# A change to a kernel

A Trainium2 kernel in raw Bass. Each change is traced through the code before it is run; then its result is given, and at the end why.

## The inputs

The reference program's inputs, by name, type and shape:

~~~text
x: float32 [64, 64, 512]
itok_B_0_6: int32 [64]
L0_cond_W: float32 [512, 512]
L0_cond_A: float32 [8, 16, 512]
L0_cond_Bm: float32 [8, 512, 16]
L0_cond_scalings: float32 [8]
L0_ffn_Wsh_up: float32 [2, 512, 256]
L0_ffn_Wsh_down: float32 [2, 256, 512]
L0_ffn_Wrt_up: float32 [16, 512, 256]
L0_ffn_Wrt_down: float32 [16, 256, 512]
L0_ffn_W_router: float32 [512, 16]
~~~

## The kernel

This version passes the check below. Parts that the changes do not touch are left out, as marked.

~~~python
from contextlib import ExitStack
import concourse.bass as bass
# ... lines 3 to 13 stand in the diff
HK = H // P
D = 256
DM = D // P
E_SH, E_RT = 2, 16
K_TOP = 2
# ... lines 19 to 21 left out
CHUNK = 256
NT = CHUNK // P
NB = CHUNK // S
NC = TOK // CHUNK
TT = TOK // P
EM = E_SH * DM
EARLY = 4
LATE = NC - EARLY
NJ = (TOK * K_TOP + E_RT * (P - 1)) // P
# ... lines 31 to 38 stand in the diff
            return ctx.enter_context(nc.sbuf_tensor(name, shape, dt))
        def sem(name):
            return ctx.enter_context(nc.semaphore(name))
        def sems(name, n=2):
            return [sem(f"{name}{s}") for s in range(n)]
        xc_dram = nc.dram_tensor("xc_dram", [TOK, H], F32, kind="Internal").ap()
# ... lines 45 to 61 stand in the diff
            for shape, dt in sizes:
# ... lines 63 to 76 stand in the diff
            return views
        wt, at_, bmt, wr = carve([((HK, H), F32), ((HK, AR), F32), ((H,), F32), ((HK, E_RT), F32)])
        ex, acc0, acc1, pref, past = carve([((TT, E_RT + 1), F32), ((TT, E_RT), F32), ((TT, E_RT), F32),
# ... lines 80 to 88 stand in the diff
        iota_p = sb("iota_p", [P, P], BF16)
        iota_j = sb("iota_j", [P, NJ])
        iota_e = sb("iota_e", [P, E_RT])
# ... lines 92 to 118 left out
        hi_f = sb("hi_f", [P, K_TOP, TT])
        lo_f = sb("lo_f", [P, K_TOP, TT])
        tile_e_f = sb("tile_e_f", [P, NJ])
# ... lines 122 to 127 stand in the diff
        XA, COND, XPOSE, LOGIT = bank[0], bank[1:3], bank[3:5], bank[5]
# ... lines 129 to 135 stand in the diff
        xa_ready, xam_ready = sem("xa_ready"), sem("xam_ready")
        cond_ready, rows_ready = sem("cond_ready"), sem("rows_ready")
        xpose_ready, condT_ready = sem("xpose_ready"), sem("condT_ready")
        rows_stored, condT_stored = sems("rows_stored"), sems("condT_stored")
        logit_ready, logit_copied, best_ready = sem("logit_ready"), sem("logit_copied"), sem("best_ready")
        place_found, top_ready = sem("place_found"), sem("top_ready")
        onehot_ready, prefix_ready = sem("onehot_ready"), sem("prefix_ready")
        shifted_ready, exp_ready = sem("shifted_ready"), sem("exp_ready")
# ... lines 144 to 150 stand in the diff
        r_up_ready, r_gelu_ready = sem("r_up_ready"), sem("r_gelu_ready")
        midT_psum, midT_ready = sem("midT_psum"), sem("midT_ready")
        r_dn_ready, rrow_ready = sem("r_dn_ready"), sem("rrow_ready")
        rrow_stored = sems("rrow_stored")
        c_idx_first, c_idx_ready = sem("c_idx_first"), sem("c_idx_ready")
        c_s_loaded, c_r_loaded = sems("c_s_loaded"), sems("c_r_loaded")
        c_half, c_ready, c_stored = sem("c_half"), sem("c_ready"), sems("c_stored")
        block = ctx.enter_context(nc.Block())
        def flat(ap):
            return ap.rearrange("p k t -> p (k t)")
        def chunk_rows(dram, c):
            return dram[bass.ds(c * CHUNK, CHUNK), :].rearrange("(t p) h -> p t h", p=P)
        def chunk_T(dram, c):
# ... lines 164 to 170 stand in the diff
                sp.dma_start(dst, src).then_inc(w_cond, 16)
            sp.dma_start(sc_col[:], scal).then_inc(w_cond, 16)
# ... lines 173 to 184 stand in the diff
                sp.wait_ge(rows_ready, NT * c + NT)
# ... lines 186 to 214 stand in the diff
            with sp.Fori(0, NJ // 2) as i:
                for s in range(2):
                    j = 2 * i + s
                    sp.wait_ge(rrow_ready, j + 1)
                    sp.dma_start(tile_rows(r_dram, j), rrow[s]).then_inc(rrow_stored[s], 16)
            def sum_loads(k, first=False):
                for s in range(2):
                    n = 2 * k + s
                    if not first:
                        sp.wait_ge(c_stored[s], 16 * k)
                    sp.dma_start(c_s[s], tile_rows(s_dram, n)).then_inc(c_s_loaded[s], 16)
            def sum_stores(k):
                for s in range(2):
                    n = 2 * k + s
                    sp.wait_ge(c_ready, n + 1)
                    sp.dma_start(tile_rows(out, n), c_s[s]).then_inc(c_stored[s], 16)
            def late_chunk(i, s, more, first=False):
                k = 2 * i + s - EARLY
                sp.wait_ge(rows_stored[s], 16 * (A_HALF + i - EARLY // 2 + 1))
                sum_loads(k, first)
                shared_chunk(i, s, more)
                sum_stores(k)
            sp.wait_ge(xgT_psum, NJ)
            for s in range(2):
                late_chunk(EARLY // 2, s, True, first=(s == 0))
            with sp.Fori(EARLY // 2 + 1, A_HALF - 1) as i:
# ... lines 241 to 247 stand in the diff
                sum_stores(k)
            for s in range(2):
                sp.wait_ge(c_stored[s], 16 * NC)
        @block.gpsimd
        def _(pool):
# ... lines 253 to 262 left out
            nc.gpsimd.memset(lower[:], 1.0).then_inc(masks, 1)
            pool.wait_ge(masks, 3)
            nc.gpsimd.affine_select(out=ident[:], in_=ident[:], compare_op=ALU.not_equal, fill=1.0, base=0,
# ... lines 266 to 279 stand in the diff
            def gather(i, s, first):
                j = 2 * i + s
                copied = idx_first if first else idx_ready
                if not first:
                    pool.wait_ge(xgT_psum, j - 1)
                nc.gpsimd.tensor_copy(slot_idx[s][:], tok[:, bass.ds(j, 1)]).then_inc(copied, 1)
# ... lines 286 to 316 left out
            with pool.Fori(EARLY // 2 + 1, A_HALF) as i:
                for s in range(2):
                    gather_back(2 * i + s - EARLY, False)
                    add_x(i, s)
            for k in range(LATE, NC):
# ... lines 322 to 387 stand in the diff
            def link(ins):
                steps[0] += 1
                ins.then_inc(v_step, 1)
                dve.wait_ge(v_step, steps[0])
            dve.wait_ge(w_cond, 6 * 16)
# ... lines 393 to 397 left out
            def mask_xa(c, s):
                dve.wait_ge(xa_ready, c + 1)
                nc.vector.tensor_tensor(
                    xam[s][:].rearrange("p (b t) -> p b t", b=NB), XA[:, 0:CHUNK].rearrange("p (b t) -> p b t", b=NB),
                    mask[:, bass.ds(c * NB, NB)].unsqueeze(2).to_broadcast([P, NB, S]), ALU.mult,
                ).then_inc(xam_ready, 1)
            def cond_T(c, i, s, first=False):
                if not first:
                    dve.wait_ge(condT_stored[s], 16 * i)
                for t in range(NT):
                    dve.wait_ge(xpose_ready, NT * c + t + 1)
                    nc.vector.tensor_copy(hid[s][:, :, t * P:(t + 1) * P],
                                          XPOSE[t][:].rearrange("p (k t) -> p k t", k=HK)).then_inc(condT_ready, 1)
            def top(c, s):
                dve.wait_ge(logit_ready, c + 1)
                nc.vector.tensor_copy(lg_c[s][:], LOGIT[:, 0:NT * E_RT].rearrange("p (t e) -> p t e", t=NT)).then_inc(logit_copied, 1)
                dve.wait_ge(logit_copied, c + 1)
                nc.vector.tensor_copy(lg[:, bass.ds(c * NT, NT), :], lg_c[s][:])
                for t in range(NT):
                    nc.vector.max(best_c[s][:, t, :], lg_c[s][:, t, :]).then_inc(best_ready, 1)
                dve.wait_ge(best_ready, c * NT + NT)
                nc.vector.tensor_copy(best[:, bass.ds(c * NT, NT), :], best_c[s][:, :, 0:K_TOP])
                for t in range(NT):
                    nc.vector.max_index(best_i_c[s][:, t, :], best_c[s][:, t, :], lg_c[s][:, t, :]).then_inc(place_found, 1)
# ... lines 422 to 446 stand in the diff
                                    ALU.subtract).then_inc(shifted_ready, 1)
            for r in range(K_TOP):
# ... lines 449 to 454 stand in the diff
            link(nc.vector.tensor_tensor(gate[:, 1, :], gate[:, 0, :], ex[:, :, E_RT], ALU.mult))
            dve.wait_ge(prefix_ready, 1)
            link(nc.vector.tensor_copy(acc0, TOT[:].rearrange("p (t e) -> p t e", t=TT)))
            src, dst, d = acc0, acc1, 1
            while d < TT:
                nc.vector.tensor_copy(dst[:, 0:d, :], src[:, 0:d, :])
                link(nc.vector.tensor_tensor(dst[:, d:, :], src[:, d:, :], src[:, :TT - d, :], ALU.add))
                src, dst, d = dst, src, 2 * d
# ... lines 463 to 488 left out
            for g in range(NG):
# ... lines 490 to 498 left out
                nc.vector.tensor_scalar(in_val[s][:, :, 1, :], in_tile[s], part_f[:], None,
                                        ALU.mult).then_inc(place_ready, 1)
# ... lines 501 to 531 stand in the diff
            def cond_products(c, i, s, first=False):
                pe.wait_ge(act_loaded[s], 16 * (i + 1))
                if not first:
                    pe.wait_ge(xam_ready, c)
                for k in range(HK):
                    last = mm(XA[:, 0:CHUNK], at_[:, k, :], act_in[s][:, k, :], start=(k == 0), stop=(k == HK - 1))
                last.then_inc(xa_ready, 1)
                for t in range(NT):
                    if not first:
                        pe.wait_ge(rows_ready, NT * c - NT + t + 1)
                    for k in range(HK):
                        last = mm(COND[t][:], act_in[s][:, k, t * P:(t + 1) * P], wt[:, k, :], start=(k == 0), stop=False)
# ... lines 544 to 575 left out
            with pe.Fori(1, A_HALF) as i:
                cond_step(2 * i, i, 0)
# ... lines 578 to 583 stand in the diff
                mm(TOT[:], ones[:], oh_sum[:].rearrange("p t e -> p (t e)"), start=True, stop=True).then_inc(prefix_ready, 1)
            def inversion_products(g):
                pe.wait_ge(place_ready, g + 1)
                for n in range(GRP):
                    last = mm(INV[:, 0:2 * NJ], in_part[g % 2][:, n, :], in_val[g % 2][:, n, :, :].rearrange("p a j -> p (a j)"),
                              start=(g == 0 and n == 0), stop=(g == NG - 1 and n == GRP - 1))
# ... lines 590 to 615 stand in the diff
            shared_up(0, 1)
            shared_down(0, 0, first=True)
# ... lines 618 to 630 left out
            def r_transpose_x(j, i, s, first=False):
# ... lines 632 to 634 left out
                for k in range(HK):
                    last = nc.tensor.transpose(R_XT[s][:, k * P:(k + 1) * P], xg[s][:, k * P:(k + 1) * P], ident[:])
                last.then_inc(xgT_psum, 1)
            def r_up(j, s, first=False):
                e = pe.value_load(tile_e[0:1, bass.ds(j, 1)], min_val=0, max_val=E_RT - 1)
                pe.wait_ge(xgT_ready, j + 1)
# ... lines 641 to 648 stand in the diff
                if not first:
                    pe.wait_ge(midT_ready, j - 1)
                for m in range(DM):
                    last = nc.tensor.transpose(R_MT[s][:, m * P:(m + 1) * P], mid[s][:, m * P:(m + 1) * P], ident[:])
                last.then_inc(midT_psum, 1)
            def r_down(j, s, first=False):
                e = pe.value_load(tile_e[0:1, bass.ds(j, 1)], min_val=0, max_val=E_RT - 1)
                pe.wait_ge(midT_ready, j + 1)
# ... lines 657 to 666 stand in the diff
            r_up(0, 0, first=True)
            r_transpose_x(1, 0, 1, first=True)
# ... lines 669 to 701 left out
def kernel(x, itok_B_0_6, L0_cond_W, L0_cond_A, L0_cond_Bm, L0_cond_scalings, L0_ffn_Wsh_up, L0_ffn_Wsh_down,
# ... lines 703 to 706 left out
    def blocks(w, e, k, n):
        return np.ascontiguousarray(np.asarray(w).reshape(e, k, P, n).transpose(2, 0, 1, 3))
    x = np.asarray(x)
    a = np.asarray(L0_cond_A).reshape(AR, H)
    arrays = {
        "xT": np.ascontiguousarray(x.reshape(NC, CHUNK, HK, P).transpose(0, 3, 2, 1)).reshape(NC, P, HK * CHUNK),
        "x_rows": np.ascontiguousarray(x.reshape(TOK, H)),
        "idx": np.asarray(itok_B_0_6),
        "WT": blocks(np.asarray(L0_cond_W).T, 1, HK, H)[:, 0],
# ... lines 716 to 725 stand in the diff
    nc = bacc.Bacc("TRN2", target_bir_lowering=False, num_devices=1)
    args = [nc.dram_tensor(name, v.shape, mybir.dt.from_np(v.dtype), kind="ExternalInput").ap()
# ... lines 728 to 732 left out
~~~

## The check

Each version is built for the chip and then run in the instruction-level simulator with its race detector on. The run must end, and the outputs must be finite and agree with the reference within bounds. A version can fail by a data race, a semaphore race, a deadlock, NaN or inf, wrong values, a read of memory that it has not written, or a refusal by the build. The simulator fills memory that was never written with NaN and refuses most reads of bytes that still belong to an earlier tile.

## Change 1, to the kernel above

~~~diff
--- before.py
+++ after.py
@@ -3,11 +3,13 @@
 from concourse import mybir
 F32 = mybir.dt.float32
 BF16 = mybir.dt.bfloat16
+F16 = mybir.dt.float16
 I32 = mybir.dt.int32
 U32 = mybir.dt.uint32
 ALU = mybir.AluOpType
 ACT = mybir.ActivationFunctionType
 AX_X = mybir.AxisListType.X
+RMAX = bass.bass_isa.ReduceOp.max
 P = 128
 B, S, H = 64, 64, 512
 TOK = B * S
@@ -31,8 +33,19 @@
 NJ += NJ % 2
 GRP = 8
 NG = TT // GRP * K_TOP
-assert EARLY == 4 and NC % 2 == 0 and NC == E_RT and EM == HK and NG == 2 * EARLY
-def adaln_moe_kernel(nc, xT, x_rows, idx, WT, AT, BmT, scal, sh_up, sh_dn, rt_up, rt_dn, w_r, out):
+WU, WD = HK * D, DM * H
+UP_HI, UP_LO, DN_HI, DN_LO = 0, WU, 2 * WU, 2 * WU + WD
+WE = 2 * (WU + WD)
+SPLITS = 2 * (E_RT + 1)
+A_HALF = NC // 2
+SCALED = SH_UP, SH_DN, RT_UP, RT_DN, C_EARLY, C_ALL = range(6)
+SH_FIRST, SH_REST, ROUTED = range(3)
+EXP_ONE = 1 << 23
+TOP = 14
+BIAS = 127
+HEAD = 2 * (TOP + 1) + H.bit_length() - 1 - (TOP + 1)
+assert EARLY == 4 and EARLY <= A_HALF and NC % 4 == 0 and NC == E_RT and EM == HK and NG == 2 * EARLY
+def adaln_moe_kernel(nc, xT, x_rows, idx, WT, AT, BmT, scal, sh_up, sh_dn, rt_w, w_r, out):
     ctx = ExitStack()
     with ctx:
         def sb(name, shape, dt=F32):
@@ -45,17 +58,22 @@
         xcT_dram = nc.dram_tensor("xcT_dram", [NC, P, HK * CHUNK], F32, kind="Internal").ap()
         s_dram = nc.dram_tensor("s_dram", [TOK, H], F32, kind="Internal").ap()
         r_dram = nc.dram_tensor("r_dram", [NJ * P, H], F32, kind="Internal").ap()
-        shu = sb("shu", [P, E_SH, HK, D])
-        shd = sb("shd", [P, E_SH, DM, H])
-        rtu = sb("rtu", [P, E_RT, HK, D])
-        rtd = sb("rtd", [P, E_RT, DM, H])
+        shw = sb("shw", [P, E_SH, WE], F16)
+        rtw = sb("rtw", [P, E_RT + 1, WE], F16)
+        def arrived(e):
+            return rtw[:, bass.ds(e, 1), :].rearrange("p a n -> p (a n)").bitcast(F32)
+        spare = rtw[:, E_RT, :].bitcast(F32)
+        condT_in = spare[:, 0:HK * CHUNK]
+        xres = spare[:, HK * CHUNK:].rearrange("p (t h) -> p t h", t=NT)
         act_in = [sb(f"act_in{s}", [P, HK, CHUNK]) for s in range(2)]
         rows = [sb(f"rows{s}", [P, NT, H]) for s in range(2)]
         hid = [sb(f"hid{s}", [P, HK, CHUNK]) for s in range(2)]
         xam = [sb(f"xam{s}", [P, CHUNK]) for s in range(2)]
-        xres = [sb(f"xres{s}", [P, NT, H]) for s in range(2)]
-        mid = [sb(f"mid{s}", [P, D]) for s in range(2)]
-        midT = [sb(f"midT{s}", [P, DM, P]) for s in range(2)]
+        actT = [v[:].rearrange("p k t -> p (k t)").bitcast(F16).rearrange("p (a k t) -> p a k t", a=2, k=HK) for v in act_in]
+        hidT = [v[:].rearrange("p k t -> p (k t)").bitcast(F16).rearrange("p (a k t) -> p a k t", a=2, k=EM) for v in hid]
+        tmp = sb("tmp", [P, EM * CHUNK])
+        mid = [tmp[:, s * D:(s + 1) * D] for s in range(2)]
+        midT = [tmp[:, (2 + s) * D:(3 + s) * D].bitcast(F16).rearrange("p (a m t) -> p a m t", a=2, m=DM) for s in range(2)]
         region = sb("region", [P, HK * H + HK * AR + H + HK * E_RT])
         def carve(sizes):
             at, views = 0, []
@@ -63,14 +81,14 @@
                 n = 1
                 for d in shape:
                     n *= d
-                words = n * (2 if dt is BF16 else 4) // 4
+                words = n * (4 if dt is F32 else 2) // 4
                 v = region[:, at:at + words]
                 at += words
                 if dt is not F32:
                     v = v.bitcast(dt)
                 if len(shape) == 2:
                     v = v.rearrange("p (a b) -> p a b", a=shape[0])
-                elif len(shape) == 3:
+                if len(shape) == 3:
                     v = v.rearrange("p (a b c) -> p a b c", a=shape[0], b=shape[1])
                 views.append(v)
             assert at <= HK * H + HK * AR + H + HK * E_RT
@@ -80,9 +98,9 @@
                                             ((TT, E_RT), F32), ((NJ, E_RT), BF16)])
         inv_bufs = carve([((GRP, P), BF16), ((GRP, NJ), BF16), ((GRP, 2, NJ), BF16)] * 2)
         in_part, in_tile, in_val = inv_bufs[0::3], inv_bufs[1::3], inv_bufs[2::3]
-        routed_bufs = carve([((H,), F32), ((HK, P), F32), ((H,), F32)] * 2)
+        routed_bufs = carve([((H,), F32), ((2, HK, P), F16), ((H,), F32)] * 2)
         xg, xgT, rrow = routed_bufs[0::3], routed_bufs[1::3], routed_bufs[2::3]
-        c_s, c_r0, c_r1 = xg, [v.rearrange("p a b -> p (a b)") for v in xgT], rrow
+        c_s, c_r0, c_r1 = carve([((H,), F32)] * 6)[0::3], carve([((H,), F32)] * 6)[1::3], carve([((H,), F32)] * 6)[2::3]
         ident = sb("ident", [P, P])
         lower = sb("lower", [P, P], BF16)
         ones = sb("ones", [P, P], BF16)
@@ -122,6 +140,17 @@
         tile_e = sb("tile_e", [P, NJ], I32)
         tok_f = sb("tok_f", [P, NJ])
         tok = sb("tok", [P, NJ], I32)
+        lot_max = sb("lot_max", [P, 2, E_RT])
+        c_chunk = sb("c_chunk", [P, NC])
+        largest = sb("largest", [P, len(SCALED)])
+        largest_all = sb("largest_all", [P, len(SCALED)])
+        expo = sb("expo", [P, len(SCALED)], I32)
+        neg_expo = sb("neg_expo", [P, len(SCALED)], I32)
+        scale = sb("scale", [P, len(SCALED)], I32)
+        unscale = sb("unscale", [P, len(SCALED)], I32)
+        un_up, to_mid, un_dn = sb("un_up", [P, 3]), sb("to_mid", [P, 3]), sb("un_dn", [P, 3])
+        def col(v, n):
+            return v[:, n:n + 1]
         slot_idx = [sb(f"slot_idx{s}", [P, 1], I32) for s in range(2)]
         row_idx = [sb(f"row_idx{s}", [P, K_TOP], I32) for s in range(2)]
         bank = [ctx.enter_context(nc.psum_tensor(f"bank{i}", [P, 512], F32)) for i in range(8)]
@@ -129,7 +158,15 @@
         PRE, TOT, INV = bank[6], bank[7], bank[0]
         UP, DOWN = bank[1:3], bank[3:5]
         R_XT, R_UP, R_MT, R_DN = [bank[0], bank[5]], bank[6:8], bank[1:3], bank[3:5]
-        w_cond, w_shared, w_routed = sem("w_cond"), sem("w_shared"), sem("w_routed")
+        w_cond, w_shared = sem("w_cond"), sem("w_shared")
+        w_loaded = sems("w_loaded", 4)
+        lot_max_ready, largest_ready, reduced, scale_ready, un_ready = (
+            sem("lot_max_ready"), sem("largest_ready"), sem("reduced"), sem("scale_ready"), sem("un_ready"))
+        w_half, w_split, c_chunk_ready = sem("w_half"), sem("w_split"), sem("c_chunk_ready")
+        condT_loaded, condT_scaled, condT_half, actT_ready = (
+            sem("condT_loaded"), sem("condT_scaled"), sem("condT_half"), sem("actT_ready"))
+        gelu_scaled, hid_half, hid_ready = sem("gelu_scaled"), sem("hid_half"), sem("hid_ready")
+        xgT_half, midT_half = sem("xgT_half"), sem("midT_half")
         iotas, masks, consts = sem("iotas"), sem("masks"), sem("consts")
         v_step = sem("v_step")
         act_loaded, act_used = sems("act_loaded"), sem("act_used")
@@ -144,7 +181,7 @@
         place_ready, place_used, sorted_ready = sem("place_ready"), sem("place_used"), sem("sorted_ready")
         up_ready, gelu_ready = sem("up_ready"), sem("gelu_ready")
         down_ready, shared_ready = sem("down_ready"), sem("shared_ready")
-        x_loaded, sum_ready = sems("x_loaded"), sem("sum_ready")
+        x_loaded, sum_ready = sem("x_loaded"), sem("sum_ready")
         idx_first, idx_ready = sem("idx_first"), sem("idx_ready")
         xg_loaded = sems("xg_loaded")
         xgT_psum, xgT_ready = sem("xgT_psum"), sem("xgT_ready")
@@ -164,7 +201,24 @@
             return dram[bass.ds(c, 1)].rearrange("a p n -> p (a n)")
         def tile_rows(dram, n):
             return dram[bass.ds(n * P, P), :]
-        A_HALF = NC // 2
+        def parts(eng, prog, hi, lo, src, half, n, done):
+            eng.tensor_copy(hi, src).then_inc(half, 1)
+            prog.wait_ge(half, n)
+            eng.tensor_tensor(lo, src, hi, ALU.subtract).then_inc(done, 1)
+        def condT_of(first):
+            return tmp[:] if first else condT_in
+        def split_condT(eng, prog, c, s, first=False):
+            prog.wait_ge(condT_scaled, c + 1)
+            if not first:
+                prog.wait_ge(up_ready, EM * c - EM)
+            parts(eng, prog, actT[s][:, 0], actT[s][:, 1], condT_of(isinstance(c, int) and c == 0).rearrange("p (k t) -> p k t", k=HK),
+                  condT_half, c + 1, actT_ready)
+        def split_hid(eng, prog, c, s, first=False):
+            prog.wait_ge(gelu_scaled, c + 1)
+            if not first:
+                prog.wait_ge(down_ready, NT * c - NT)
+            parts(eng, prog, hidT[s][:, 0], hidT[s][:, 1], tmp[:].rearrange("p (k t) -> p k t", k=EM),
+                  hid_half, c + 1, hid_ready)
         @block.sync
         def _(sp):
             for dst, src in ((at_, AT), (wt, WT), (bmt, BmT), (wr, w_r)):
@@ -173,12 +227,12 @@
             sp.dma_start(idx_b[:], idx.partition_broadcast(P)).then_inc(w_cond, 16)
             for c in range(2):
                 sp.dma_start(flat(act_in[c][:]), chunk_T(xT, c)).then_inc(act_loaded[c], 16)
-            sp.dma_start(shu[:], sh_up).then_inc(w_shared, 16)
-            sp.dma_start(shd[:], sh_dn).then_inc(w_shared, 16)
+            sp.dma_start(arrived(0), sh_up).then_inc(w_shared, 16)
+            sp.dma_start(spare, sh_dn).then_inc(w_shared, 16)
+            for r in range(4):
+                sp.dma_start(arrived(r + 1), rt_w[:, r, :]).then_inc(w_loaded[r], 16)
             def cond_chunk(i, s, more):
                 c = 2 * i + s
-                sp.dma_start(rtu[:, bass.ds(c, 1)], rt_up[:, bass.ds(c, 1)]).then_inc(w_routed, 16)
-                sp.dma_start(rtd[:, bass.ds(c, 1)], rt_dn[:, bass.ds(c, 1)]).then_inc(w_routed, 16)
                 if more:
                     sp.wait_ge(act_used, c + 1)
                     sp.dma_start(flat(act_in[s][:]), chunk_T(xT, c + 2)).then_inc(act_loaded[s], 16)
@@ -186,29 +240,38 @@
                 sp.dma_start(chunk_rows(xc_dram, c), rows[s][:]).then_inc(rows_stored[s], 16)
                 sp.wait_ge(condT_ready, NT * c + NT)
                 sp.dma_start(chunk_T(xcT_dram, c), flat(hid[s][:])).then_inc(condT_stored[s], 16)
-            with sp.Fori(0, A_HALF - 1) as i:
+            with sp.Fori(0, E_RT // 4 - 1) as i:
                 for s in range(2):
                     cond_chunk(i, s, True)
+                    sp.wait_ge(w_split, 2)
+                    for r in (2 * s, 2 * s + 1):
+                        n = 4 * i + r
+                        sp.wait_ge(lot_max_ready, n + 1)
+                        sp.dma_start(arrived(n + 5), rt_w[:, bass.ds(n + 4, 1), :].rearrange("p a n -> p (a n)")).then_inc(w_loaded[r], 16)
+            with sp.Fori(E_RT // 4 - 1, A_HALF - 1) as i:
+                for s in range(2):
+                    cond_chunk(i, s, True)
+            sp.wait_ge(condT_stored[0], 16)
+            sp.dma_start(condT_of(True), chunk_T(xcT_dram, 0)).then_inc(condT_loaded, 16)
             for s in range(2):
                 cond_chunk(A_HALF - 1, s, False)
-            def load_condT(c, s):
-                sp.dma_start(flat(act_in[s][:]), chunk_T(xcT_dram, c)).then_inc(act_loaded[s], 16)
-            def load_x(c, s):
-                sp.dma_start(xres[s][:], chunk_rows(x_rows, c)).then_inc(x_loaded[s], 16)
+            def load_condT(c):
+                sp.dma_start(condT_in, chunk_T(xcT_dram, c)).then_inc(condT_loaded, 16)
+            def load_x(c):
+                sp.dma_start(xres, chunk_rows(x_rows, c)).then_inc(x_loaded, 16)
+            sp.wait_ge(w_split, SPLITS)
             for s in range(2):
-                load_x(s, s)
-                sp.wait_ge(act_used, NC)
                 sp.wait_ge(condT_stored[s], 16 * A_HALF)
-                load_condT(s, s)
+            load_x(0)
             def shared_chunk(i, s, more):
                 c = 2 * i + s
                 if more:
-                    sp.wait_ge(up_ready, EM * c + EM)
-                    load_condT(c + 2, s)
+                    sp.wait_ge(actT_ready, c + 1)
+                    load_condT(c + 1)
                 sp.wait_ge(sum_ready, c + 1)
                 sp.dma_start(chunk_rows(s_dram, c), rows[s][:]).then_inc(rows_stored[s], 16)
                 if more:
-                    load_x(c + 2, s)
+                    load_x(c + 1)
             with sp.Fori(0, EARLY // 2) as i:
                 for s in range(2):
                     shared_chunk(i, s, True)
@@ -241,7 +304,7 @@
                 for s in range(2):
                     late_chunk(i, s, True)
             for s in range(2):
-                late_chunk(A_HALF - 1, s, False)
+                late_chunk(A_HALF - 1, s, s == 0)
             for k in range(LATE, NC):
                 sp.wait_ge(rows_stored[k % 2], 16 * (A_HALF + k // 2 + 1))
                 sum_loads(k)
@@ -266,14 +329,27 @@
                                     pattern=[[-1, P]], channel_multiplier=1).then_inc(consts, 1)
             nc.gpsimd.affine_select(out=lower[:], in_=lower[:], compare_op=ALU.is_gt, fill=0.0, base=0,
                                     pattern=[[1, P]], channel_multiplier=-1).then_inc(consts, 1)
+            def reduce_max(n, a, b):
+                pool.wait_ge(largest_ready, n)
+                nc.gpsimd.partition_all_reduce(largest_all[:, a:b], largest[:, a:b], P, RMAX).then_inc(reduced, 1)
+            reduce_max(1, SH_UP, RT_UP)
+            reduce_max(2, RT_UP, C_ALL)
             def add_x(i, s):
                 c = 2 * i + s
                 pool.wait_ge(shared_ready, NT * c + NT)
-                pool.wait_ge(x_loaded[s], 16 * (i + 1))
-                nc.gpsimd.tensor_tensor(rows[s][:], rows[s][:], xres[s][:], ALU.add).then_inc(sum_ready, 1)
-            with pool.Fori(0, EARLY // 2) as i:
-                for s in range(2):
-                    add_x(i, s)
+                pool.wait_ge(x_loaded, 16 * (c + 1))
+                nc.gpsimd.tensor_tensor(rows[s][:], rows[s][:], xres, ALU.add).then_inc(sum_ready, 1)
+            for c in range(EARLY + 2):
+                if c < 2:
+                    pool.wait_ge(act_used, NC - 1 + c)
+                if c <= EARLY:
+                    split_condT(nc.gpsimd, pool, c, c % 2, first=c < 2)
+                if c == 1:
+                    reduce_max(3, C_ALL, C_ALL + 1)
+                if 1 <= c <= EARLY:
+                    split_hid(nc.gpsimd, pool, c - 1, (c - 1) % 2, first=c < 3)
+                if c >= 2:
+                    add_x((c - 2) // 2, c % 2)
             pool.wait_ge(sorted_ready, 1)
             for s in range(2):
                 pool.wait_ge(rows_stored[s], 16 * A_HALF)
@@ -322,66 +398,117 @@
                 gather_back(k, False)
         @block.scalar
         def _(act):
+            def high(dst, src, n):
+                nc.scalar.activation(dst, src, ACT.Copy, scale=col(scale, n).bitcast(F32)).then_inc(w_half, 1)
+            def high_routed(e):
+                act.wait_ge(w_split, 2 * e + 1)
+                high(rtw[:, bass.ds(e, 1), UP_HI:UP_HI + WU].rearrange("p a n -> p (a n)"), arrived(e + 1)[:, 0:WU], RT_UP)
+                act.wait_ge(w_split, 2 * e + 2)
+                high(rtw[:, bass.ds(e, 1), DN_HI:DN_HI + WD].rearrange("p a n -> p (a n)"), arrived(e + 1)[:, WU:], RT_DN)
+            def scale_condT(c, n=C_ALL):
+                act.wait_ge(condT_loaded, 16 * (c + 1))
+                v = condT_of(isinstance(c, int) and c == 0)
+                nc.scalar.activation(v, v, ACT.Copy, scale=col(scale, n).bitcast(F32)).then_inc(condT_scaled, 1)
             def cond_rows(i, s, first=False):
                 c = 2 * i + s
                 if not first:
                     act.wait_ge(rows_stored[s], 16 * i)
+                    act.wait_ge(c_chunk_ready, c - 1)
                 for t in range(NT):
                     act.wait_ge(cond_ready, NT * c + t + 1)
                     nc.scalar.copy(rows[s][:, t, :], COND[t][:]).then_inc(rows_ready, 1)
-            for s in range(2):
-                cond_rows(0, s, first=True)
-            with act.Fori(1, A_HALF) as i:
-                for s in range(2):
-                    cond_rows(i, s)
+            cond_rows(0, 0, first=True)
+            cond_rows(0, 1, first=True)
+            act.wait_ge(scale_ready, 1)
+            high(shw[:, :, UP_HI:UP_HI + WU], arrived(0).rearrange("p (e n) -> p e n", e=E_SH), SH_UP)
+            high(shw[:, :, DN_HI:DN_HI + WD], spare.rearrange("p (e n) -> p e n", e=E_SH), SH_DN)
+            cond_rows(1, 0)
+            with act.Fori(1, A_HALF // 2) as i:
+                cond_rows(i, 1)
+                cond_rows(i + 1, 0)
+            act.wait_ge(scale_ready, 2)
+            with act.Fori(A_HALF // 2, A_HALF - 1) as i:
+                cond_rows(i, 1)
+                for n in range(2):
+                    high_routed(4 * i - NC + n)
+                cond_rows(i + 1, 0)
+                for n in range(2):
+                    high_routed(4 * i - NC + 2 + n)
+            scale_condT(0, C_EARLY)
+            cond_rows(A_HALF - 1, 1)
+            for n in range(4):
+                high_routed(E_RT - 4 + n)
             act.wait_ge(shifted_ready, 1)
             nc.scalar.activation(ex, ex, ACT.Exp).then_inc(exp_ready, 1)
-            def gelus(i, s):
-                c = 2 * i + s
+            def gelus(c, n=SH_REST, first=False):
+                if not first:
+                    act.wait_ge(hid_ready, c)
                 for em in range(EM):
                     act.wait_ge(up_ready, EM * c + em + 1)
-                    nc.scalar.activation(hid[s][:, em, :], UP[em % 2][:, 0:CHUNK], ACT.Gelu).then_inc(gelu_ready, 1)
-            def shared_rows(i, s):
+                    nc.scalar.activation(tmp[:, em * CHUNK:(em + 1) * CHUNK], UP[em % 2][:, 0:CHUNK], ACT.Gelu,
+                                         scale=col(un_up, n)).then_inc(gelu_ready, 1)
+                act.wait_ge(gelu_ready, EM * c + EM)
+                nc.scalar.activation(tmp[:], tmp[:], ACT.Copy, scale=col(to_mid, n)).then_inc(gelu_scaled, 1)
+            def shared_rows(i, s, n=SH_REST):
                 c = 2 * i + s
                 act.wait_ge(rows_stored[s], 16 * (A_HALF + i))
                 for t in range(NT):
                     act.wait_ge(down_ready, NT * c + t + 1)
-                    nc.scalar.copy(rows[s][:, t, :], DOWN[t][:]).then_inc(shared_ready, 1)
-            def shared_phase(i0, i1):
-                gelus(i0, 0)
-                with act.Fori(i0, i1 - 1) as i:
-                    gelus(i, 1)
-                    shared_rows(i, 0)
-                    gelus(i + 1, 0)
-                    shared_rows(i, 1)
-                gelus(i1 - 1, 1)
-                shared_rows(i1 - 1, 0)
-                shared_rows(i1 - 1, 1)
-            for s in range(2):
-                act.wait_ge(condT_stored[s], 16 * A_HALF)
-            shared_phase(0, EARLY // 2)
+                    nc.scalar.activation(rows[s][:, t, :], DOWN[t][:], ACT.Copy, scale=col(un_dn, n)).then_inc(shared_ready, 1)
+            act.wait_ge(un_ready, 1)
+            scale_condT(1, C_EARLY)
+            act.wait_ge(actT_ready, 1)
+            gelus(0, SH_FIRST, first=True)
+            for c in range(1, EARLY):
+                if c + 1 == EARLY:
+                    act.wait_ge(un_ready, 3)
+                scale_condT(c + 1, C_EARLY if c + 1 < EARLY else C_ALL)
+                gelus(c, SH_FIRST)
+                shared_rows((c - 1) // 2, (c - 1) % 2, SH_FIRST)
+            shared_rows((EARLY - 1) // 2, (EARLY - 1) % 2, SH_FIRST)
             def r_gelu(j, s):
                 act.wait_ge(r_up_ready, j + 1)
-                nc.scalar.activation(mid[s][:], R_UP[s][:, 0:D], ACT.Gelu).then_inc(r_gelu_ready, 1)
+                nc.scalar.activation(mid[s], R_UP[s][:, 0:D], ACT.Gelu, scale=col(un_up, ROUTED)).then_inc(r_gelu_ready, 1)
+            def r_high(j, s):
+                act.wait_ge(xgT_psum, j + 1)
+                nc.scalar.activation(xgT[s][:, 0], R_XT[s][:].rearrange("p (k t) -> p k t", k=HK), ACT.Copy,
+                                     scale=col(scale, C_ALL).bitcast(F32)).then_inc(xgT_half, 1)
             def r_rows(j, i, s, first=False):
                 if not first:
                     act.wait_ge(rrow_stored[s], 16 * i)
                 act.wait_ge(r_dn_ready, j + 1)
-                nc.scalar.copy(rrow[s], R_DN[s][:]).then_inc(rrow_ready, 1)
+                nc.scalar.activation(rrow[s], R_DN[s][:], ACT.Copy, scale=col(un_dn, ROUTED)).then_inc(rrow_ready, 1)
+            r_high(0, 0)
             r_gelu(0, 0)
+            r_high(1, 1)
             r_gelu(1, 1)
+            r_high(2, 0)
             r_rows(0, 0, 0, first=True)
             r_gelu(2, 0)
+            r_high(3, 1)
             r_rows(1, 0, 1, first=True)
             with act.Fori(1, NJ // 2 - 1) as i:
                 r_gelu(2 * i + 1, 1)
+                r_high(2 * i + 2, 0)
                 r_rows(2 * i, i, 0)
                 r_gelu(2 * i + 2, 0)
+                r_high(2 * i + 3, 1)
                 r_rows(2 * i + 1, i, 1)
             r_gelu(NJ - 1, 1)
             r_rows(NJ - 2, NJ // 2 - 1, 0)
             r_rows(NJ - 1, NJ // 2 - 1, 1)
-            shared_phase(EARLY // 2, A_HALF)
+            scale_condT(EARLY + 1)
+            gelus(EARLY)
+            with act.Fori(EARLY // 2, A_HALF - 1) as i:
+                scale_condT(2 * i + 2)
+                gelus(2 * i + 1)
+                shared_rows(i, 0)
+                scale_condT(2 * i + 3)
+                gelus(2 * i + 2)
+                shared_rows(i, 1)
+            gelus(NC - 1)
+            shared_rows(A_HALF - 1, 0)
+            shared_rows(A_HALF - 1, 1)
         @block.vector
         def _(dve):
             steps = [0]
@@ -422,25 +549,90 @@
                 dve.wait_ge(place_found, c * NT + NT)
                 nc.vector.tensor_copy(chosen[:, :, bass.ds(c * NT, NT)],
                                       best_i_c[s][:, :, 0:K_TOP].rearrange("p t r -> p r t")).then_inc(top_ready, 1)
+            def row_max(c, s):
+                dve.wait_ge(rows_ready, NT * c + NT)
+                nc.vector.tensor_reduce(c_chunk[:, bass.ds(c, 1)], rows[s][:].rearrange("p t h -> p (t h)"), AX_X, ALU.max,
+                                        apply_absolute_value=True).then_inc(c_chunk_ready, 1)
+            def lot_maxima(c, i, s):
+                for r in (2 * s, 2 * s + 1):
+                    e = 4 * i + r
+                    dve.wait_ge(w_loaded[r], 16 * (i + 1))
+                    nc.vector.tensor_reduce(lot_max[:, :, bass.ds(e, 1)].rearrange("p u a -> p (u a)"),
+                                            arrived(e + 1).rearrange("p (u n) -> p u n", u=2), AX_X, ALU.max,
+                                            apply_absolute_value=True).then_inc(lot_max_ready, 1)
+            def scales(n, a, b):
+                dve.wait_ge(reduced, n)
+                link(nc.vector.tensor_scalar(expo[:, a:b], largest_all[:, a:b].bitcast(I32), 255 * EXP_ONE, None, ALU.bitwise_and))
+                link(nc.vector.tensor_scalar(neg_expo[:, a:b], expo[:, a:b], float(30 * EXP_ONE), -1.0, ALU.max, ALU.mult))
+                link(nc.vector.tensor_scalar(unscale[:, a:b], neg_expo[:, a:b], -1.0, float(-TOP * EXP_ONE), ALU.mult, ALU.add))
+                nc.vector.tensor_scalar(scale[:, a:b], neg_expo[:, a:b], float((TOP + 2 * BIAS) * EXP_ONE), None,
+                                        ALU.add).then_inc(scale_ready, 1)
+            def result_scales(n, c, up, dn):
+                link(nc.vector.tensor_tensor(col(un_up, n), col(unscale, c).bitcast(F32), col(unscale, up).bitcast(F32), ALU.mult))
+                nc.vector.tensor_scalar(col(to_mid, n).bitcast(I32), col(un_up, n).bitcast(I32), -1.0,
+                                        float((2 * BIAS - HEAD) * EXP_ONE), ALU.mult, ALU.add)
+                nc.vector.scalar_tensor_tensor(col(un_dn, n), col(un_up, n), float(1 << HEAD), col(unscale, dn).bitcast(F32),
+                                               ALU.mult, ALU.mult).then_inc(un_ready, 1)
+            def low(dst, src, n, hi, half):
+                dve.wait_ge(w_half, half)
+                nc.vector.scalar_tensor_tensor(dst, src, col(scale, n).bitcast(F32), hi, ALU.mult, ALU.subtract).then_inc(w_split, 1)
+            def low_routed(e):
+                def part(at):
+                    return rtw[:, bass.ds(e, 1), at:at + WU].rearrange("p a n -> p (a n)")
+                low(part(UP_LO), arrived(e + 1)[:, 0:WU], RT_UP, part(UP_HI), 2 * e + 3)
+                low(part(DN_LO), arrived(e + 1)[:, WU:], RT_DN, part(DN_HI), 2 * e + 4)
             mask_xa(0, 0)
+            dve.wait_ge(w_shared, 2 * 16)
+            nc.vector.tensor_reduce(col(largest, SH_UP), arrived(0), AX_X, ALU.max, apply_absolute_value=True)
+            nc.vector.tensor_reduce(col(largest, SH_DN), spare, AX_X, ALU.max,
+                                    apply_absolute_value=True).then_inc(largest_ready, 1)
             mask_xa(1, 1)
             cond_T(0, 0, 0, first=True)
             top(0, 0)
+            row_max(0, 0)
+            scales(1, SH_UP, RT_UP)
+            low(shw[:, :, UP_LO:UP_LO + WU], arrived(0).rearrange("p (e n) -> p e n", e=E_SH), SH_UP, shw[:, :, UP_HI:UP_HI + WU], 1)
+            low(shw[:, :, DN_LO:DN_LO + WD], spare.rearrange("p (e n) -> p e n", e=E_SH), SH_DN, shw[:, :, DN_HI:DN_HI + WD], 2)
+            lot_maxima(0, 0, 0)
             mask_xa(2, 0)
             cond_T(1, 0, 1, first=True)
             top(1, 1)
-            with dve.Fori(1, A_HALF - 1) as i:
-                mask_xa(2 * i + 1, 1)
-                cond_T(2 * i, i, 0)
-                top(2 * i, 0)
-                mask_xa(2 * i + 2, 0)
-                cond_T(2 * i + 1, i, 1)
-                top(2 * i + 1, 1)
+            row_max(1, 1)
+            lot_maxima(1, 0, 1)
+            with dve.Fori(1, A_HALF // 2) as i:
+                for s in range(2):
+                    c = 2 * i + s
+                    mask_xa(c + 1, 1 - s)
+                    cond_T(c, i, s)
+                    top(c, s)
+                    row_max(c, s)
+                    lot_maxima(c, i, s)
+            dve.wait_ge(c_chunk_ready, A_HALF)
+            dve.wait_ge(lot_max_ready, E_RT)
+            nc.vector.tensor_reduce(largest[:, RT_UP:RT_DN + 1], lot_max[:], AX_X, ALU.max)
+            nc.vector.tensor_reduce(col(largest, C_EARLY), c_chunk[:, 0:A_HALF], AX_X, ALU.max).then_inc(largest_ready, 1)
+            scales(2, RT_UP, C_ALL)
+            result_scales(SH_FIRST, C_EARLY, SH_UP, SH_DN)
+            with dve.Fori(A_HALF // 2, A_HALF - 1) as i:
+                for s in range(2):
+                    c = 2 * i + s
+                    mask_xa(c + 1, 1 - s)
+                    cond_T(c, i, s)
+                    top(c, s)
+                    row_max(c, s)
+                    for n in range(2):
+                        low_routed(2 * c - NC + n)
             mask_xa(NC - 1, 1)
             cond_T(NC - 2, A_HALF - 1, 0)
             top(NC - 2, 0)
+            row_max(NC - 2, 0)
+            for n in range(2):
+                low_routed(E_RT - 4 + n)
             cond_T(NC - 1, A_HALF - 1, 1)
             top(NC - 1, 1)
+            row_max(NC - 1, 1)
+            dve.wait_ge(c_chunk_ready, NC)
+            nc.vector.tensor_reduce(col(largest, C_ALL), c_chunk[:], AX_X, ALU.max).then_inc(largest_ready, 1)
             dve.wait_ge(top_ready, NC)
             nc.vector.tensor_tensor(ex[:, :, 0:E_RT], lg[:], best[:, :, 0:1].to_broadcast([P, TT, E_RT]), ALU.subtract)
             nc.vector.tensor_tensor(ex[:, :, E_RT:E_RT + 1], best[:, :, 1:2], best[:, :, 0:1],
@@ -449,6 +641,11 @@
                 link(nc.vector.tensor_tensor(oh[r][:], iota_e[:].unsqueeze(1).to_broadcast([P, TT, E_RT]),
                                              chosen[:, r, :].unsqueeze(2).to_broadcast([P, TT, E_RT]), ALU.is_equal))
             nc.vector.tensor_tensor(oh_sum[:], oh[0][:], oh[1][:], ALU.add).then_inc(onehot_ready, 1)
+            for n in range(2, 4):
+                low_routed(E_RT - 4 + n)
+            scales(3, C_ALL, C_ALL + 1)
+            result_scales(SH_REST, C_ALL, SH_UP, SH_DN)
+            result_scales(ROUTED, C_ALL, RT_UP, RT_DN)
             dve.wait_ge(exp_ready, 1)
             link(nc.vector.tensor_reduce(zsum[:], ex[:, :, 0:E_RT], AX_X, ALU.add))
             link(nc.vector.reciprocal(gate[:, 0, :], zsum[:]))
@@ -501,31 +698,51 @@
             dve.wait_ge(place_used, NG)
             link(nc.vector.tensor_scalar(tok_f[:], INV[:, 0:NJ], float(P), None, ALU.mult))
             nc.vector.tensor_tensor(tok[:], tok_f[:], INV[:, NJ:2 * NJ], ALU.add).then_inc(sorted_ready, 1)
-            def copy_xgT(j, s):
-                dve.wait_ge(xgT_psum, j + 1)
-                nc.vector.tensor_copy(xgT[s], R_XT[s][:].rearrange("p (k t) -> p k t", k=HK)).then_inc(xgT_ready, 1)
-            def copy_midT(j, s):
+            def low_xgT(j, s):
+                dve.wait_ge(xgT_half, j + 1)
+                nc.vector.scalar_tensor_tensor(xgT[s][:, 1], R_XT[s][:].rearrange("p (k t) -> p k t", k=HK),
+                                               col(scale, C_ALL).bitcast(F32), xgT[s][:, 0], ALU.mult, ALU.subtract).then_inc(xgT_ready, 1)
+            def split_midT(j, s):
                 dve.wait_ge(midT_psum, j + 1)
-                nc.vector.tensor_copy(midT[s][:], R_MT[s][:, 0:D].rearrange("p (m t) -> p m t", m=DM)).then_inc(midT_ready, 1)
-            copy_xgT(0, 0)
+                src = R_MT[s][:, 0:D].rearrange("p (m t) -> p m t", m=DM)
+                nc.vector.tensor_scalar(midT[s][:, 0], src, col(to_mid, ROUTED), None, ALU.mult).then_inc(midT_half, 1)
+                dve.wait_ge(midT_half, j + 1)
+                nc.vector.scalar_tensor_tensor(midT[s][:, 1], src, col(to_mid, ROUTED), midT[s][:, 0],
+                                               ALU.mult, ALU.subtract).then_inc(midT_ready, 1)
+            low_xgT(0, 0)
             with dve.Fori(0, NJ // 2 - 1) as i:
-                copy_xgT(2 * i + 1, 1)
-                copy_midT(2 * i, 0)
-                copy_xgT(2 * i + 2, 0)
-                copy_midT(2 * i + 1, 1)
-            copy_xgT(NJ - 1, 1)
-            copy_midT(NJ - 2, 0)
-            copy_midT(NJ - 1, 1)
-            with dve.Fori(0, TT // 2) as i:
-                for s in range(2):
-                    n = 2 * i + s
-                    dve.wait_ge(c_s_loaded[s], 16 * (i + 1))
-                    dve.wait_ge(c_r_loaded[s], K_TOP * 16 * (i + 1))
+                low_xgT(2 * i + 1, 1)
+                split_midT(2 * i, 0)
+                low_xgT(2 * i + 2, 0)
+                split_midT(2 * i + 1, 1)
+            low_xgT(NJ - 1, 1)
+            split_midT(NJ - 2, 0)
+            split_midT(NJ - 1, 1)
+            def sums(k):
+                for s in range(2):
+                    n = 2 * k + s
+                    dve.wait_ge(c_s_loaded[s], 16 * (k + 1))
+                    dve.wait_ge(c_r_loaded[s], K_TOP * 16 * (k + 1))
                     nc.vector.scalar_tensor_tensor(c_s[s], c_r0[s], gate[:, 0, bass.ds(n, 1)], c_s[s],
                                                    ALU.mult, ALU.add).then_inc(c_half, 1)
                     dve.wait_ge(c_half, n + 1)
                     nc.vector.scalar_tensor_tensor(c_s[s], c_r1[s], gate[:, 1, bass.ds(n, 1)], c_s[s],
                                                    ALU.mult, ALU.add).then_inc(c_ready, 1)
+            split_condT(nc.vector, dve, EARLY + 1, 1)
+            split_hid(nc.vector, dve, EARLY, 0)
+            sums(0)
+            with dve.Fori(EARLY // 2, A_HALF - 1) as i:
+                c = 2 * i + 1
+                split_condT(nc.vector, dve, c + 1, 0)
+                split_hid(nc.vector, dve, c, 1)
+                sums(c - EARLY)
+                split_condT(nc.vector, dve, c + 2, 1)
+                split_hid(nc.vector, dve, c + 1, 0)
+                sums(c + 1 - EARLY)
+            split_hid(nc.vector, dve, NC - 1, 1)
+            sums(LATE - 1)
+            with dve.Fori(LATE, NC) as k:
+                sums(k)
         @block.tensor
         def _(pe):
             mm = nc.tensor.matmul
@@ -578,6 +795,7 @@
                 cond_step(2 * i + 1, i, 1)
             cond_transposes(NC - 1, 1)
             router_products(NC - 1, 1)
+            PASSES = ((0, 0), (0, 1), (1, 0))
             def prefix_products():
                 pe.wait_ge(onehot_ready, 1)
                 mm(PRE[:], lower[:], oh_sum[:].rearrange("p t e -> p (t e)"), start=True, stop=True)
@@ -590,26 +808,30 @@
                 last.then_inc(place_used, 1)
             def shared_up(i, s, first=False):
                 c = 2 * i + s
-                pe.wait_ge(act_loaded[s], 16 * (A_HALF + i + 1))
+                pe.wait_ge(actT_ready, c + 1)
                 for em in range(EM):
                     e, m = em // DM, em % DM
                     if not (first and em < 2):
                         pe.wait_ge(gelu_ready, EM * c + em - 1)
                     for k in range(HK):
-                        last = mm(UP[em % 2][:, 0:CHUNK], shu[:, e, k, m * P:(m + 1) * P], act_in[s][:, k, :],
-                                  start=(k == 0), stop=(k == HK - 1))
+                        for n, (wp, xp) in enumerate(PASSES):
+                            w0 = (UP_HI, UP_LO)[wp] + k * D + m * P
+                            last = mm(UP[em % 2][:, 0:CHUNK], shw[:, e, w0:w0 + P], actT[s][:, xp, k, :],
+                                      start=(k == 0 and n == 0), stop=(k == HK - 1 and n == 2))
                     last.then_inc(up_ready, 1)
             def shared_down(i, s, first=False):
                 c = 2 * i + s
-                pe.wait_ge(gelu_ready, EM * c + EM)
+                pe.wait_ge(hid_ready, c + 1)
                 for t in range(NT):
                     if not first:
                         pe.wait_ge(shared_ready, NT * c - NT + t + 1)
                     for em in range(EM):
-                        last = mm(DOWN[t][:], hid[s][:, em, t * P:(t + 1) * P], shd[:, em // DM, em % DM, :],
-                                  start=(em == 0), stop=(em == EM - 1))
+                        for n, (xp, wp) in enumerate(PASSES):
+                            w0 = (DN_HI, DN_LO)[wp] + em % DM * H
+                            last = mm(DOWN[t][:], hidT[s][:, xp, em, t * P:(t + 1) * P], shw[:, em // DM, w0:w0 + H],
+                                      start=(em == 0 and n == 0), stop=(em == EM - 1 and n == 2))
                     last.then_inc(down_ready, 1)
-            pe.wait_ge(w_shared, 2 * 16)
+            pe.wait_ge(w_split, 2)
             pe.wait_ge(rows_ready, TT)
             shared_up(0, 0, first=True)
             prefix_products()
@@ -641,8 +863,10 @@
                 if not first:
                     pe.wait_ge(r_gelu_ready, j - 1)
                 for k in range(HK):
-                    last = mm(R_UP[s][:, 0:D], xgT[s][:, k, :], rtu[:, bass.ds(e, 1), k, :].rearrange("p a d -> p (a d)"),
-                              start=(k == 0), stop=(k == HK - 1))
+                    for n, (xp, wp) in enumerate(PASSES):
+                        w0 = (UP_HI, UP_LO)[wp] + k * D
+                        last = mm(R_UP[s][:, 0:D], xgT[s][:, xp, k, :], rtw[:, bass.ds(e, 1), w0:w0 + D].rearrange("p a d -> p (a d)"),
+                                  start=(k == 0 and n == 0), stop=(k == HK - 1 and n == 2))
                 last.then_inc(r_up_ready, 1)
             def r_transpose_mid(j, s, first=False):
                 pe.wait_ge(r_gelu_ready, j + 1)
@@ -657,10 +881,12 @@
                 if not first:
                     pe.wait_ge(rrow_ready, j - 1)
                 for m in range(DM):
-                    last = mm(R_DN[s][:], midT[s][:, m, :], rtd[:, bass.ds(e, 1), m, :].rearrange("p a h -> p (a h)"),
-                              start=(m == 0), stop=(m == DM - 1))
+                    for n, (xp, wp) in enumerate(PASSES):
+                        w0 = (DN_HI, DN_LO)[wp] + m * H
+                        last = mm(R_DN[s][:], midT[s][:, xp, m, :], rtw[:, bass.ds(e, 1), w0:w0 + H].rearrange("p a h -> p (a h)"),
+                                  start=(m == 0 and n == 0), stop=(m == DM - 1 and n == 2))
                 last.then_inc(r_dn_ready, 1)
-            pe.wait_ge(w_routed, 2 * E_RT * 16)
+            pe.wait_ge(w_split, SPLITS)
             pe.wait_ge(sorted_ready, 1)
             pe.wait_ge(shared_ready, NT * EARLY)
             r_transpose_x(0, 0, 0, first=True)
@@ -716,10 +942,10 @@
         "AT": blocks(a.T, 1, HK, AR)[:, 0],
         "BmT": np.ascontiguousarray(np.asarray(L0_cond_Bm).transpose(0, 2, 1)).reshape(AR, H),
         "scal": np.repeat(np.asarray(L0_cond_scalings), RANK).reshape(AR, 1),
-        "sh_up": blocks(L0_ffn_Wsh_up, E_SH, HK, D),
-        "sh_dn": blocks(L0_ffn_Wsh_down, E_SH, DM, H),
-        "rt_up": blocks(L0_ffn_Wrt_up, E_RT, HK, D),
-        "rt_dn": blocks(L0_ffn_Wrt_down, E_RT, DM, H),
+        "sh_up": blocks(L0_ffn_Wsh_up, E_SH, HK, D).reshape(P, E_SH * WU),
+        "sh_dn": blocks(L0_ffn_Wsh_down, E_SH, DM, H).reshape(P, E_SH * WD),
+        "rt_w": np.concatenate([blocks(L0_ffn_Wrt_up, E_RT, HK, D).reshape(P, E_RT, WU),
+                                blocks(L0_ffn_Wrt_down, E_RT, DM, H).reshape(P, E_RT, WD)], axis=2),
         "w_r": blocks(L0_ffn_W_router, 1, HK, E_RT)[:, 0],
     }
     arrays = {name: np.ascontiguousarray(v) for name, v in arrays.items()}
~~~

### Trace

1. Hunks in order.
- Constants: WU = 4·256 = 1024, WD = 2·512 = 1024, WE = 4096, SPLITS = 34, A_HALF = 8, HEAD = 24.
- Buffers: `shw` and `rtw` in F16 replace four F32 weight tensors. `spare` is slot 16 of `rtw` and holds `condT_in` and `xres`. `actT` and `hidT` alias `act_in` and `hid`. `tmp` holds `mid`, `midT` and the gelu output. `carve` handles F16.
- New small tensors and semaphores: `w_loaded`, `w_half`, `w_split`, `condT_loaded`, `condT_scaled`, `actT_ready`, `hid_ready`, `xgT_half` and others. `x_loaded` becomes one semaphore.
- SP: weight loads in rotation, and `condT` through one buffer.
- Pool: `reduce_max`, splits of chunks 0..4, `add_x`.
- ACT: `high`, `scale_condT`, scaled gelus and evacuations.
- DVE: maxima, scales, lows, splits, sums.
- PE: three passes per product.

2. Space. Old weights, `xres`, `mid` and `midT` take 147456 + 8192 + 4096 = 159744 bytes per partition. New `shw` 16384, `rtw` 17·8192 = 139264 and `tmp` 4096 also make 159744. Growth is a few hundred bytes of columns, and the full total cannot be formed because tensors are left out.

3. Do highs overwrite raw weights? Lot e arrives in slot e+1, and its highs and lows go to slot e. `high_routed(e)` waits `w_split` 2e+1 before UP_HI. That count is the two shared lows plus all lows through lot e-1's up part, so lot e-1's raw up half, which shares those bytes, has been read. 2e+2 covers the down half. `low` waits `w_half` 2e+3 and 2e+4, the matching highs. The last reload, n = 11, puts lot 15 in slot 16 over `sh_dn`, and `sp.wait_ge(w_split, 2)` closes that.

4. Are reloads ordered on their semaphore? `lot_max_ready` ≥ n+1 precedes the next DMA on `w_loaded[r]`, so only one is in flight per semaphore. The Trainium skill's DMA page warns that two in-flight DMAs can fill one count; here they cannot.

5. Exponent arithmetic. All values are k·2^23 with |k| < 256 or near it, exact in the fp32 ALU. Scale is 2^(14-E), giving magnitudes below 2^15. The hidden bound is 2^39·2^-24 = 2^15, below F16's limit.

6. Conditioning phase, first trips. DVE blocks in `scales(1)` and `low(..., 1)`. ACT reaches the shared highs after `cond_rows(0, 1)`, which needs `xam_ready` 2, and `mask_xa(1, 1)` stands earlier on DVE. At c = 2, `c_chunk_ready` ≥ 1 is given by `row_max(0, 0)`, also earlier. In the middle, DVE at c = 8 needs `high_routed(0)`, which ACT issues after chunk 9's rows; `mask_xa(9)` opens that iteration, so it moves.

7. End of that phase. ACT in `high_routed(15)` waits `w_split` 31, the up low of lot 14. DVE reaches it after `onehot_ready` without needing ACT's exp. Lots 14 and 15 then bring `w_split` to 34. SP passes `sp.wait_ge(w_split, SPLITS)` and issues `load_x(0)`.

8. Can DVE hang in `scales(3, ...)`? It needs `reduced` 3, issued by Pool in trip c = 1 after `split_condT(1)`. That needs `condT_scaled` 2, so ACT `scale_condT(1)`, so `condT_loaded` 32. SP in `shared_chunk` for c = 0 waits `actT_ready` 1 (Pool trip 0, from `tmp`) and issues `load_condT(1)`. This chain finishes: `condT_loaded` = 32, `condT_scaled` = 2, `actT_ready` = 2.

9. Next trip: who loads chunk 2? In `shared_chunk`, SP runs for c = 0:
`sp.wait_ge(actT_ready, c + 1)`, `load_condT(c + 1)`, `sp.wait_ge(sum_ready, c + 1)`, store, `load_x(c + 1)`.
`load_condT(2)` belongs to c = 1, so SP must first pass `sum_ready` ≥ 1. No other line loads chunk 2.

10. Who gives `sum_ready` 1? Only `add_x`, on Pool. In `for c in range(EARLY + 2)`, trip 1 does `split_condT(1)`, `reduce_max(3)` and `split_hid(0)`, with no `add_x`. Trip 2 first runs `split_condT(2)`, then `split_hid(1)`, then `add_x(0, 0)`. `split_condT(2)` opens with `prog.wait_ge(condT_scaled, 3)`.

11. Who gives `condT_scaled` 3? ACT's loop trip c = 1 runs `scale_condT(2)`, which waits `condT_loaded` ≥ 48. The value is 32 and the third load is SP's `load_condT(2)`. The cycle is:
SP at `sum_ready` 1 → Pool at `condT_scaled` 3 → ACT at `condT_loaded` 48 → SP.
Could Pool's order alone be blamed? No: `add_x(0)` also needs `shared_ready` 2, from `shared_rows(0, 0)`, which ACT issues after `scale_condT(2)` and `gelus(1)`. ACT and SP therefore block each other through a second path.

12. Might a loop form or another increment release it? The SP Fori has i = 0, s = 0 then s = 1 in the printed order. `condT_loaded` gets increments only from the `tmp` load of chunk 0 and from `load_condT`. The first gives 16 and chunk 1 gives 32. Nothing else reaches 48.

13. Remaining places. In the routed part, `r_high(j+2)` follows `r_gelu(j)`, so `r_up(j)` has read `xgT[s]`. `low_xgT` waits `xgT_half`, so the ACT and DVE reads of the R_XT bank are ordered. `gelus(EARLY)` writes `tmp` after `r_rows(NJ - 1)`, past the last read of `midT`. The late phase repeats the SP order: `load_condT(c + 1)` follows `sum_ready` of the previous chunk, while ACT scales chunk 2i+2 before evacuating chunk 2i. The first cycle is met before it. The PE's left-out lines do not enter this cycle.

14. Forecast. No earlier race or value fault was found in the printed lines. The circular wait in steps 9 to 11 has fixed counts on in-order programs, so it is met on every schedule. SP, Pool and ACT should stop in the early shared phase, with `sum_ready` 0, `condT_scaled` 2 and `condT_loaded` 32.

Verdict before the run: it deadlocks (chance of passing: 3 in 100).

### Result

The version deadlocked.

~~~text
DeadlockException: Deadlock detected!
simulate(): machine quiescent with 53 timeline(s) still parked — deadlock:
  core 0 I-1222: parked on SemWait { wait: SyncWait { sync_type: semaphore, id: 114, ant_name: Some("condT_loaded"), wait_mode: sem_ge_imm, wait_value: Some(48), wait_reg: None }, receive_overhead_ns: 8 }
  core 0 I-2244: parked on SemWait { wait: SyncWait { sync_type: semaphore, id: 150, ant_name: Some("place_used"), wait_mode: sem_ge_imm, wait_value: Some(1), wait_reg: None }, receive_overhead_ns: 7 }
[cut]
~~~

## Trying a fix

Steps 9 to 11 found this cycle. I-1222, parked at `condT_loaded` 48, is ACT's `scale_condT(2)`; I-2244, at `place_used` 1, is DVE waiting for PE, which needs ACT's `gelus(1)`. The repair must issue `load_condT(c + 2)` before the `sum_ready` wait, in late chunks too.

~~~diff
--- before.py
+++ after.py
@@ -264,9 +264,11 @@
                 sp.wait_ge(condT_stored[s], 16 * A_HALF)
             load_x(0)
+            sp.wait_ge(actT_ready, 1)
+            load_condT(1)
             def shared_chunk(i, s, more):
                 c = 2 * i + s
-                if more:
-                    sp.wait_ge(actT_ready, c + 1)
-                    load_condT(c + 1)
+                if not (isinstance(i, int) and i == A_HALF - 1):
+                    sp.wait_ge(actT_ready, c + 2)
+                    load_condT(c + 2)
                 sp.wait_ge(sum_ready, c + 1)
                 sp.dma_start(chunk_rows(s_dram, c), rows[s][:]).then_inc(rows_stored[s], 16)
~~~

Chunk c+2 is now loaded once chunk c+1 is split and before `sum_ready` c+1, so `scale_condT(c + 2)` no longer needs the sum of chunk c. The `actT_ready` wait still guards the single buffer and keeps one load in flight. Loads end at chunk 15, since only the last pair skips them. Late DVE order needs only `sums(c - 5)`. The risk is a second fault in the routed or late phase, where PE and Pool lines are left out. Chance of passing: 77 in 100.

The patched version passed the check.

The run confirms that the two-ahead load breaks the cycle and that no later fault stops the check; the patched version was not run on a chip. It cures the fault and gives up no part of the change: `condT_in` stays single, guarded by `actT_ready`. No run tested the late chunks' load apart from the early ones. That I-2244 is DVE's wait rests on a left-out line, so it is likely only.

## Why change 1 failed

The rule comes from the code: each engine's waits run in program order, so a load must stand ahead of any wait whose count needs that load. Before the change `shared_chunk` issued `load_condT(c + 2)` into one of two buffers behind `up_ready`, ahead of its `sum_ready` wait. A chip would hang on the same waits as the failing version (not run).

The trace in hindsight. Steps 9 to 11 decided it and hold. Step 11's second path, through `shared_ready` 2, shows that Pool's order alone is not to blame. The message confirms the semaphore and the awaited count; it does not print the 32. Step 13's repeat of the order in the late phase was real in the code but not reached; in the patched version the late chunks use the same two-ahead load. The space total in step 2 stayed unformed because of left-out tensors; the failing build got as far as the simulator, so space was no obstacle.

To carry over. When a change replaces two load buffers by one and moves the next load, list for each in-order queue what it must pass before issuing load n + 1. Then check that the consumer's queue does not need that load before it produces what the loader waits for.
